# A change to a kernel

A Trainium2 kernel in Tile for eight cores. Each change is traced through the code before it is run; then its result is given, and at the end why.

## The inputs

From the reference program:

~~~python
kernel_name = 'mk_cond_resid_d4_seqx_r2_8e56ab'
~~~

The reference program's inputs, by name, type and shape, before any split over the cores:

~~~text
x: bfloat16 [2, 2048, 512]
cond_1024: bfloat16 [2, 512]
L0_cond_W1: bfloat16 [512, 512]
L0_cond_b1: bfloat16 [512]
L0_cond_W2: bfloat16 [512, 512]
L0_cond_b2: bfloat16 [512]
L1_cond_Wx: bfloat16 [512, 512]
L1_cond_Wh: bfloat16 [512, 512]
L1_cond_b: bfloat16 [512]
L2_cond_W_router: bfloat16 [8, 1024]
L2_cond_router_bias: bfloat16 [8]
L2_cond_s_w1: bfloat16 [2, 1024, 512]
L2_cond_s_w3: bfloat16 [2, 1024, 512]
L2_cond_s_w2: bfloat16 [2, 512, 1024]
L2_cond_r_w1: bfloat16 [8, 512, 512]
L2_cond_r_w2: bfloat16 [8, 512, 512]
L3_cond_W: bfloat16 [512, 1024]
L3_cond_b: bfloat16 [512]
L3_cond_alpha: bfloat16 [512]
~~~

## The kernel

This version passes the check below. Lines that stand in the diff are not repeated here, as marked.

~~~python
# ... lines 1 to 3 stand in the diff
from concourse import mybir
from concourse.libnrt import PhysicalAddress, get_dma_mask_from_physical, logical_to_physical_core_id
ACT = mybir.ActivationFunctionType
ALU = mybir.AluOpType
AX = mybir.AxisListType
BF = mybir.dt.bfloat16
F32 = mybir.dt.float32
I32 = mybir.dt.int32
ALLC = ("core_a", "core_b", "hbm")
L = 4
NCH = 512 // L
W1 = 10
N0, N1 = 12, 20
W3 = N0 + N1
HALO = W3 // L
C1 = NCH + HALO
# ... lines 20 to 36 stand in the diff
    out = outs[0]
    xf = ins["x"][:, :, :].flatten_outer_dims()
    GROUPS = [list(range(8))]
    ident_d = nc.inline_tensor(np.eye(128).astype(ml_dtypes.bfloat16), name="ident_c")
    pidt = np.zeros((8, 12), dtype=np.float32)
    pidt[0, :4] = pidt[4, :4] = 1.0
    pidt[:, 4:] = np.eye(8)
    pid_d = nc.inline_tensor(pidt, name="pid_c")
    tab = np.zeros((8, 20), dtype=np.float32)
    for e in range(8):
        tab[e, 0:e] = 1.0
        tab[e, 8:16] = np.arange(8)
        tab[e, 16] = e
        tab[e, 17] = e + 1
    tab_d = nc.inline_tensor(tab, name="tab_c")
    eps_d = nc.inline_tensor((1e-6 * np.arange(8, dtype=np.float32)).reshape(1, 8), name="eps_c")
    with tc.sbuf_pool(name="cst", bufs=1) as cst, tc.sbuf_pool(name="nat", bufs=1) as nat, \
         tc.sbuf_pool(name="work", bufs=2) as work:
        w0n = nat.tile([128, 2, 4, 512], BF, name="w0n", tag="a")
        for i, nm in enumerate(["L0_cond_W1", "L0_cond_W2"]):
            nc.scalar.dma_start(out=w0n[:, i, :, :], in_=ins[nm][:, :].rearrange("(j p) k -> p j k", p=128))
        ident = cst.tile([128, 128], BF, name="ident")
        nc.sync.dma_start(out=ident[:], in_=ident_d[:])
        vec = nat.tile([24, 128], BF, name="vec")
        for i, nm in enumerate(["L0_cond_b1", "L0_cond_b2", "L1_cond_b", "L3_cond_b", "L3_cond_alpha"]):
            nc.gpsimd.dma_start(out=vec[4 + 4 * i:8 + 4 * i, :], in_=ins[nm][:].rearrange("(k p) -> k p", p=128))
        tabs = cst.tile([8, 20], F32, name="tabs")
        nc.sync.dma_start(out=tabs[:], in_=tab_d[:])
        rb = ins["L2_cond_router_bias"][:]
        bcol = cst.tile([8, 1], BF, name="bcol")
        nc.sync.dma_start(out=bcol[:], in_=rb.unsqueeze(1))
        brow = cst.tile([8, 8], BF, name="brow")
        nc.sync.dma_start(out=brow[:], in_=rb.partition_broadcast(8))
        pid = nc.sync.partition_id()
        nc.sync.dma_start(out=vec[0:4, :], in_=ins["cond_1024"][bass.ds(pid // 4, 1), :].rearrange("a (k p) -> (a k) p", p=128))
        pidv = cst.tile([128, 12], F32, name="pidv")
        nc.sync.dma_start(out=pidv[:], in_=pid_d[bass.ds(pid, 1), :].rearrange("a b -> (a b)").partition_broadcast(128))
        xn = nat.tile([128, 5, 512], BF, name="xn", tag="c")
        halo0 = nc.sync.snap(nc.s_assert_within(pid * 512 - (pid > 0) * XH, 0, 3584))
# ... lines 76 to 89 stand in the diff
        nc.gpsimd.dma_start(out=wr[:], in_=ins["L2_cond_W_router"][:, :])
        every_s = cst.tile([128, 8, 3072], BF, name="every_s")
        every_r = cst.tile([128, 8, 4096], BF, name="every_r")
        x0 = cst.tile([128, 4, L, XCH], BF, name="x0")
        xw = cst.tile([128, 4, L, XCH], BF, name="xw")
        h1 = cst.tile([128, 4, L, C1], BF, name="h1")
# ... lines 96 to 103 stand in the diff
            V.tensor_scalar(gtm[:], brow[:], bcf[:], None, op0=ALU.is_gt)
            eqm = work.tile([8, 8], F32, name="eqm")
            V.scalar_tensor_tensor(eqm[:], brow[:], bcf[:], tabs[:, 0:8], op0=ALU.is_equal, op1=ALU.mult)
            V.tensor_tensor(gtm[:], gtm[:], eqm[:], op=ALU.add)
            rank = work.tile([8, 1], F32, name="rank")
            V.tensor_reduce(rank[:], gtm[:], axis=AX.X, op=ALU.add)
            perm = cst.tile([8, 8], BF, name="perm")
            V.tensor_scalar(perm[:], tabs[:, 8:16], rank[:], None, op0=ALU.is_equal)
            ecol = work.tile([8, 1], BF, name="ecol")
            V.tensor_copy(ecol[:], tabs[:, 16:17])
            po = psT.tile([1, 8], F32, name="po", tag="t")
            PE.matmul(po[:], ecol[:], perm[:], start=True, stop=True)
            osel = work.tile([1, 8], F32, name="osel")
            V.tensor_tensor(osel[:], po[:], pidv[0:1, 4:12], op=ALU.mult)
            mye = work.tile([1, 1], F32, name="mye")
            V.tensor_reduce(mye[:], osel[:], axis=AX.X, op=ALU.add)
            myi = cst.tile([1, 1], I32, name="myi")
            V.tensor_copy(myi[:], mye[:])
            my_e = nc.sync.value_load(myi[0:1, 0:1], min_val=0, max_val=7)
            rn = nat.tile([128, 2, 4, 512], BF, name="rn", tag="a")
            nc.sync.dma_start(out=rn[:, 0, :, :], in_=ins["L2_cond_r_w1"][bass.ds(my_e, 1), :, :].rearrange("e (j p) d -> p (e j) d", p=128))
            nc.sync.dma_start(out=rn[:, 1, :, :], in_=ins["L2_cond_r_w2"][bass.ds(my_e, 1), :, :].rearrange("e (j p) f -> p (e j) f", p=128))
            w3n = nat.tile([128, 4, 1024], BF, name="w3n")
            nc.sync.dma_start(out=w3n[:], in_=ins["L3_cond_W"][:, :].rearrange("(j p) k -> p j k", p=128))
            pv = psT.tile([128, 24], BF, name="pv", tag="t")
            PE.transpose(pv[:], vec[:], ident[:24, :24])
            vcol = cst.tile([128, 24], F32, name="vcol")
            V.tensor_copy(vcol[:], pv[:])
            qb = cst.tile([128, 4], BF, name="qb")
            V.tensor_copy(qb[:], pv[:, 0:4])
            w0t = nat.tile([128, 2, 4, 512], BF, name="w0t", tag="b")
            for i in range(2):
                for j in range(4):
                    pt = psT.tile([128, 4, 128], BF, name="pt", tag="t")
                    for k in range(4):
                        PE.transpose(pt[:, k, :], w0n[:, i, j, k * 128:(k + 1) * 128], ident[:])
                    dst = w0t[:, i, :, j * 128:(j + 1) * 128]
                    if j % 2 == 0:
                        V.tensor_copy(dst, pt[:])
                    else:
                        S.copy(dst, pt[:])
            def xpose(a):
                n = XH if a == 4 else 128
                c0 = 0 if a == 4 else XH // L + (128 // L) * a
                pt = psT.tile([128, 4, 128], BF, name="pt", tag="t")
                for k in range(4):
                    PE.transpose(pt[:, k, :n], xn[:n, a, k * 128:(k + 1) * 128], ident[:n, :n])
                for k in range(4):
                    src = pt[:, k, :n].rearrange("p (c o) -> p o c", o=L)
                    dst = x0[:, k, :, c0:c0 + n // L]
                    if k % 2 == 0:
                        V.tensor_copy(dst, src)
                    else:
                        S.copy(dst, src)
            def matvec(i, src):
                pu = psT.tile([128, 4], F32, name="pu", tag="t")
                for j in range(4):
                    for k in range(4):
                        PE.matmul(pu[:, j:j + 1], w0t[:, i, k, j * 128:(j + 1) * 128], src[:, k:k + 1], start=(k == 0), stop=(k == 3))
                return pu
            pu = matvec(0, qb)
            u0 = work.tile([128, 4], F32, name="u0")
            V.tensor_tensor(u0[:], pu[:], vcol[:, 4:8], op=ALU.add)
            sg0 = work.tile([128, 4], F32, name="sg0")
            S.activation(sg0[:], u0[:], ACT.Sigmoid)
            g0 = work.tile([128, 4], BF, name="g0")
            V.tensor_tensor(g0[:], u0[:], sg0[:], op=ALU.mult)
            pu2 = matvec(1, g0)
            u1 = work.tile([128, 4], F32, name="u1")
            V.tensor_tensor(u1[:], pu2[:], vcol[:, 8:12], op=ALU.add)
            gate = cst.tile([128, 4], F32, name="gate")
            S.activation(gate[:], u1[:], ACT.Sigmoid)
            V.tensor_scalar(gate[:], gate[:], 2.0, None, op0=ALU.add)
            for a in (4, 0, 1, 2, 3):
                xpose(a)
# ... lines 179 to 184 stand in the diff
                    for k in range(4):
                        PE.matmul(px[:], wx[:, k, m * 128:(m + 1) * 128], x0[:, k, 2 * hf:2 * hf + 2, :].rearrange("p o c -> p (o c)"), start=(k == 0), stop=(k == 3))
                    dst = xw[:, m, 2 * hf:2 * hf + 2, :].rearrange("p o c -> p (o c)")
                    if m % 2 == 0:
# ... lines 189 to 204 stand in the diff
                    pt = psT.tile([128, 4, 128], BF, name="pt", tag="t")
                    for j in range(4):
                        PE.transpose(pt[:, j, :], rn[:, i, j, k * 128:(k + 1) * 128], ident[:])
                    V.tensor_copy(mine_r[:, i, k, :].rearrange("p (j f) -> p j f", j=4), pt[:])
            inc_r = cc.remote_dma_broadcast_einops(every_r[:], mine_r[:].rearrange("p i k f -> p (i k f)"), remote_sem=cc.sems[1], repeat="R p f -> S p R f")
            cc.wait_inc(cc.sems[1], inc_r, acquire=[every_r[:]])
            state = [None, None]
            ent1 = []
            for s in range(W1 + L):
# ... lines 214 to 229 stand in the diff
                                PE.matmul(ps[:, m, :], wh[:, k, m * 128:(m + 1) * 128], state[g][:, k, :], start=False, stop=(m == 3 and k == 3))
                        S.activation(hn, ps[:], ACT.Tanh)
# ... lines 232 to 249 stand in the diff
            wrt = cst.tile([128, 8, 8], BF, name="wrt")
            pw = psT.tile([128, 8, 8], BF, name="pw", tag="t")
            for k in range(8):
                PE.transpose(pw[:, k, :], wr[:, k * 128:(k + 1) * 128], perm[:])
            V.tensor_copy(wrt[:], pw[:])
            pb = psT.tile([128, 8], F32, name="pb", tag="t")
            PE.matmul(pb[:], bcol[:, 0:1].broadcast_to([8, 128]), perm[:], start=True, stop=True)
            rbias = cst.tile([128, 8], F32, name="rbias")
            V.tensor_tensor(rbias[:], pb[:], epsv[:], op=ALU.subtract)
            pq = psT.tile([128, 8], F32, name="pq", tag="t")
            for k in range(4):
                PE.matmul(pq[:], qb[:, k:k + 1].broadcast_to([128, 128]), wrt[:, 4 + k, :], start=(k == 0), stop=(k == 3))
            qlog = cst.tile([128, 8], F32, name="qlog")
            V.tensor_copy(qlog[:], pq[:])
            w3t = cst.tile([128, 8, 512], BF, name="w3t")
            for k in range(8):
                pt = psT.tile([128, 4, 128], BF, name="pt", tag="t")
                for j in range(4):
# ... lines 268 to 282 stand in the diff
            pl = psB.tile([TB, NB, 8], F32, name="pl", tag="u")
            for b in range(NB):
                for k in range(4):
                    PE.matmul(pl[:, b, :], x2f[:, k, b * TB:(b + 1) * TB], wrt[:, k, :], start=(k == 0), stop=(k == 3))
            def rt(name):
                return work.tile([TB, NB, 8], F32, name=name, bufs=1)
            def rs(name):
                return work.tile([TB, NB], F32, name=name, bufs=1)
            def bc8(ap):
                return ap.unsqueeze(1).broadcast_to([TB, NB, 8])
            def bcl(t):
                return t[:].unsqueeze(2).broadcast_to([TB, NB, 8])
            lg = rt("lg")
            V.tensor_tensor(lg[:], pl[:], bc8(qlog[:TB, :]), op=ALU.add)
            sc = rt("sc")
            S.activation(sc[:], lg[:], ACT.Sigmoid)
            sl = rt("sl")
            V.tensor_tensor(sl[:], sc[:], bc8(rbias[:TB, :]), op=ALU.add)
            m1 = rs("m1")
            V.tensor_reduce(m1[:], sl[:], axis=AX.X, op=ALU.max)
            top = rt("top")
            V.tensor_tensor(top[:], sl[:], bcl(m1), op=ALU.is_ge)
            s2 = rt("s2")
            V.scalar_tensor_tensor(s2[:], top[:], -1e30, sl[:], op0=ALU.mult, op1=ALU.add)
            m2 = rs("m2")
            V.tensor_reduce(m2[:], s2[:], axis=AX.X, op=ALU.max)
            sel = rt("sel")
            V.tensor_tensor(sel[:], sl[:], bcl(m2), op=ALU.is_ge)
            gm = rt("gm")
            V.tensor_tensor(gm[:], sel[:], sc[:], op=ALU.mult)
            dn = rs("dn")
            V.tensor_reduce(dn[:], gm[:], axis=AX.X, op=ALU.add)
            hi = rs("hi")
            V.tensor_scalar(hi[:], dn[:], 1e-9, 0.5, op0=ALU.is_gt, op1=ALU.mult)
            low = rs("low")
            V.tensor_scalar(low[:], dn[:], 1e-9, 0.25, op0=ALU.is_le, op1=ALU.mult)
            rc = rs("rc")
            V.tensor_scalar(rc[:], dn[:], 1e-9, None, op0=ALU.add)
            V.reciprocal(rc[:], rc[:])
            V.tensor_tensor(rc[:], rc[:], hi[:], op=ALU.mult)
            V.tensor_tensor(gm[:], gm[:], bcl(rc), op=ALU.mult)
            V.tensor_tensor(sel[:], sel[:], bcl(low), op=ALU.mult)
            gb = work.tile([TB, NB, 8], BF, name="gb", bufs=1)
            V.tensor_tensor(gb[:], gm[:], sel[:], op=ALU.add)
            gts = cst.tile([8, L * C1], BF, name="gts")
            for b0 in range(0, NB, 4):
                pg = psB.tile([8, 4, TB], BF, name="pg", tag="v")
                for b in range(4):
                    PE.transpose(pg[:, b, :], gb[:, b0 + b, :], ident[:TB, :TB])
                V.tensor_copy(gts[:, b0 * TB:(b0 + 4) * TB], pg[:].rearrange("p b t -> p (b t)"))
            gmx = work.tile([8, 1], F32, name="gmx")
            V.tensor_reduce(gmx[:], gts[:], axis=AX.X, op=ALU.max)
            used = work.tile([8, 1], BF, name="used")
            V.tensor_scalar(used[:], gmx[:], 0.0, tabs[:, 17:18], op0=ALU.is_gt, op1=ALU.mult)
            pn = psB.tile([1, 8], BF, name="pn", tag="v")
            PE.transpose(pn[:], used[:], ident[:8, :8])
            nsf = work.tile([1, 1], F32, name="nsf")
# ... lines 340 to 430 stand in the diff
                phys = [logical_to_physical_core_id(arm.logical - rank + r, arm.node_id_4, trn_type="TRN2") for r in range(8)]
                masks = [get_dma_mask_from_physical(p, phys[0]) for p in phys]
                pa = PhysicalAddress.from_phys(phys[0], node_id=arm.node_id_4)
# ... lines 434 to 517 stand in the diff
~~~

## The check

Each version is built for the chip and then run in the instruction-level simulator with its race detector on. The run must end, and the outputs must be finite and agree with the reference within bounds. A version can fail by a data race, a semaphore race, a deadlock, NaN or inf, wrong values, a read of memory that it has not written, or a refusal by the build. The simulator fills memory that was never written with NaN and refuses most reads of bytes that still belong to an earlier tile. Tile gives a tile its slot at its first write; tiles of one tag take their slots in the order in which the code first writes them, while other ready work may be reordered; a deadlock over slots is found when the kernel is built.

## Change 1, to the kernel above

~~~diff
--- before.py
+++ after.py
@@ -1,3 +1,4 @@
+from contextlib import ExitStack
 import ml_dtypes
 import numpy as np
 import concourse.bass as bass
@@ -20,17 +21,11 @@
 PRE = -(-W1 // L)
 XCH = C1 + PRE
 XH = (HALO + PRE) * L
-CG = C1 // 2
-TH = L * CG
-GS = [CG - HALO, NCH - CG + HALO]
-GLO = [0, CG - HALO]
+N3 = NCH // 2
+CL = [0, N3 + HALO, C1]
 FIXED = 3
 def input_shard_spec():
-    return {
-        "L2_cond_s_w1": (None, ALLC, None),
-        "L2_cond_s_w3": (None, ALLC, None),
-        "L2_cond_s_w2": (None, None, ALLC),
-    }
+    return {}
 def kernel(tc, ins, outs):
     nc = tc.nc
     V, S, PE, G = nc.vector, nc.scalar, nc.tensor, nc.gpsimd
@@ -76,14 +71,14 @@
         nc.sync.dma_start(out=xn[:, 0:4, :], in_=xf[bass.ds(pid * 512, 512), :].rearrange("(a p) d -> p a d", p=128))
         nc.sync.dma_start(out=xn[0:XH, 4, :], in_=xf[bass.ds(halo0, XH), :])
         wx = nat.tile([128, 4, 512], BF, name="wx", tag="wx")
-        nc.scalar.dma_start(out=wx[:], in_=ins["L1_cond_Wx"][:, :].rearrange("(k p) m -> p k m", p=128))
-        wh = nat.tile([128, 4, 512], BF, name="wh", tag="wh")
-        nc.scalar.dma_start(out=wh[:], in_=ins["L1_cond_Wh"][:, :].rearrange("(k p) m -> p k m", p=128))
+        nc.sync.dma_start(out=wx[:], in_=ins["L1_cond_Wx"][:, :].rearrange("(k p) m -> p k m", p=128))
         sn = nat.tile([128, 2, 2, 512], BF, name="sn", tag="sn")
         for i, nm in enumerate(["L2_cond_s_w1", "L2_cond_s_w3"]):
-            nc.sync.dma_start(out=sn[:, :, i, :], in_=ins[nm][:, :, :].rearrange("e p d -> p e d"))
+            nc.sync.dma_start(out=sn[:, :, i, :], in_=ins[nm][:, bass.ds(pid * 128, 128), :].rearrange("e p d -> p e d"))
         s2n = nat.tile([128, 2, 4, 128], BF, name="s2n", tag="s2n")
-        nc.sync.dma_start(out=s2n[:].rearrange("p e j f -> p (e j) f"), in_=ins["L2_cond_s_w2"][:, :, :].rearrange("e (j p) f -> p (e j) f", p=128))
+        nc.sync.dma_start(out=s2n[:].rearrange("p e j f -> p (e j) f"), in_=ins["L2_cond_s_w2"][:, :, bass.ds(pid * 128, 128)].rearrange("e (j p) f -> p (e j) f", p=128))
+        wh = nat.tile([128, 4, 512], BF, name="wh", tag="wh")
+        nc.sync.dma_start(out=wh[:], in_=ins["L1_cond_Wh"][:, :].rearrange("(k p) m -> p k m", p=128))
         epsv = cst.tile([128, 8], F32, name="epsv")
         nc.gpsimd.dma_start(out=epsv[:], in_=eps_d[:, :].rearrange("a b -> (a b)").partition_broadcast(128))
         wr = nat.tile([8, 1024], BF, name="wr")
@@ -96,8 +91,13 @@
         first = cst.tile([128, 4], I32, name="first")
         V.tensor_copy(first[:], pidv[:, 0:4])
         stat = cst.tile([128, 24], F32, name="stat")
+        warm = cst.tile([128, 128], BF, name="warm")
+        G.memset(warm[:], 0.0)
         with tc.collective(replica_groups=GROUPS, shared_outs=[every_s[:], every_r[:]], sems=2) as cc, \
              tc.psum_pool(name="psA", bufs=2) as psA, tc.psum_pool(name="psT", bufs=2) as psT:
+            pt = psT.tile([128, 4, 128], BF, name="ptw", tag="t")
+            for _ in range(36):
+                PE.transpose(pt[:, 0, :], warm[:], warm[:])
             bcf = work.tile([8, 1], F32, name="bcf")
             V.tensor_copy(bcf[:], bcol[:])
             gtm = work.tile([8, 8], F32, name="gtm")
@@ -179,6 +179,16 @@
             for hf in (1, 0):
                 for k in range(4):
                     V.tensor_scalar(x0[:, k, 2 * hf:2 * hf + 2, :], x0[:, k, 2 * hf:2 * hf + 2, :], gate[:, k:k + 1], None, op0=ALU.mult)
+            mine_s = nat.tile([128, 6, 512], BF, name="mine_s", tag="d")
+            for e in range(2):
+                for i in range(3):
+                    pt = psT.tile([128, 4, 128], BF, name="pt", tag="t")
+                    for k in range(4):
+                        src = sn[:, e, i, k * 128:(k + 1) * 128] if i < 2 else s2n[:, e, k, :]
+                        PE.transpose(pt[:, k, :], src, ident[:])
+                    V.tensor_copy(mine_s[:, 3 * e + i, :].rearrange("p (k f) -> p k f", k=4), pt[:])
+            inc_s = cc.remote_dma_broadcast_einops(every_s[:], mine_s[:].rearrange("p a b -> p (a b)"), remote_sem=cc.sems[0], repeat="R p f -> S p R f")
+            cc.wait_inc(cc.sems[0], inc_s, acquire=[every_s[:]])
             for hf in (1, 0):
                 for m in range(4):
                     px = psT.tile([128, 2 * XCH], F32, name="px", tag="t")
@@ -189,16 +199,6 @@
                         V.tensor_scalar(dst, px[:], vcol[:, 12 + m:13 + m], None, op0=ALU.add)
                     else:
                         S.activation(dst, px[:], ACT.Identity, bias=vcol[:, 12 + m:13 + m])
-            mine_s = nat.tile([128, 6, 512], BF, name="mine_s", tag="c")
-            for e in range(2):
-                for i in range(3):
-                    pt = psT.tile([128, 4, 128], BF, name="pt", tag="t")
-                    for k in range(4):
-                        src = sn[:, e, i, k * 128:(k + 1) * 128] if i < 2 else s2n[:, e, k, :]
-                        PE.transpose(pt[:, k, :], src, ident[:])
-                    V.tensor_copy(mine_s[:, 3 * e + i, :].rearrange("p (k f) -> p k f", k=4), pt[:])
-            inc_s = cc.remote_dma_broadcast_einops(every_s[:], mine_s[:].rearrange("p a b -> p (a b)"), remote_sem=cc.sems[0], repeat="R p f -> S p R f")
-            cc.wait_inc(cc.sems[0], inc_s, acquire=[every_s[:]])
             mine_r = nat.tile([128, 2, 4, 512], BF, name="mine_r", tag="b")
             for i in range(2):
                 for k in range(4):
@@ -214,16 +214,16 @@
                 so = (s - W1) % L
                 jc = PRE + (s - W1) // L
                 for g in range(2):
-                    lo = g * CG
-                    xs = xw[:, :, so, jc + lo:jc + lo + CG]
+                    lo, n = CL[g], CL[g + 1] - CL[g]
+                    xs = xw[:, :, so, jc + lo:jc + lo + n]
                     if s >= W1:
-                        hn = h1[:, :, s - W1, lo:lo + CG]
+                        hn = h1[:, :, s - W1, lo:lo + n]
                     else:
-                        hn = work.tile([128, 4, CG], BF, name="hw%d" % g, tag="hw%d" % g)[:]
+                        hn = work.tile([128, 4, n], BF, name="hw%d" % g, tag="hw%d" % g)[:]
                     if s == 0:
                         S.activation(hn, xs, ACT.Tanh)
                     else:
-                        ps = psA.tile([128, 4, CG], F32, name="ps1%d" % g, tag="ps1%d" % g)
+                        ps = psA.tile([128, 4, n], F32, name="ps1%d" % g, tag="ps1%d" % g)
                         PE.matmul(ps[:], ident[:], xs, start=True, stop=False)
                         for m in range(4):
                             for k in range(4):
@@ -232,18 +232,20 @@
                     if g == 0 and s < W1 and so == L - 1:
                         V.copy_predicated(hn[:, :, HALO + (W1 - s - 1) // L], first[:], qb[:])
                     if s == W1 - 1:
-                        ent = cst.tile([128, 4, CG], BF, name="ent1%d" % g)
-                        V.tensor_copy(ent[:], hn)
+                        ent = cst.tile([128, 4, n], BF, name="ent1%d" % g)
+                        G.tensor_copy(ent[:], hn)
                         ent1.append(ent)
                     state[g] = hn
-            V.tensor_copy(stat[:, 0:4], ent1[0][:, :, HALO])
-            V.tensor_copy(stat[:, 4:8], h1[:, :, L - 1, C1 - 1])
+            G.tensor_copy(stat[:, 0:4], ent1[0][:, :, HALO])
+            G.tensor_copy(stat[:, 4:8], h1[:, :, L - 1, C1 - 1])
             df = nat.tile([128, 4, C1], F32, name="df", tag="wx")
-            V.memset(df[:], 0.0)
-            V.tensor_tensor(df[:, :, 1:CG], ent1[0][:, :, 1:CG], h1[:, :, L - 1, 0:CG - 1], op=ALU.subtract)
-            V.tensor_tensor(df[:, :, CG:C1], ent1[1][:], h1[:, :, L - 1, CG - 1:C1 - 1], op=ALU.subtract)
-            zc = work.tile([128, 4], F32, name="zc")
-            V.memset(zc[:], 0.0)
+            G.memset(df[:], 0.0)
+            for g in range(2):
+                lo, n = CL[g], CL[g + 1] - CL[g]
+                b = 1 - g
+                G.tensor_tensor(df[:, :, lo + b:lo + n], ent1[g][:, :, b:], h1[:, :, L - 1, lo + b - 1:lo + n - 1], op=ALU.subtract)
+            zc = cst.tile([128, 4], F32, name="zc")
+            G.memset(zc[:], 0.0)
             for c in range(HALO + 1):
                 V.copy_predicated(df[:, :, c], first[:], zc[:])
             V.tensor_reduce(stat[:, 16:17], df[:].rearrange("p a b -> p (a b)"), axis=AX.X, op=ALU.max, apply_absolute_value=True)
@@ -268,15 +270,89 @@
                     PE.transpose(pt[:, j, :], w3n[:, j, k * 128:(k + 1) * 128], ident[:])
                 V.tensor_copy(w3t[:, k, :].rearrange("p (j f) -> p j f", j=4), pt[:])
         x2 = h1
-        for hf in range(2):
-            cs = slice(hf * CG, (hf + 1) * CG)
+        for g in range(2):
+            lo, hi = CL[g], CL[g + 1]
             for k in range(4):
-                V.tensor_tensor(x2[:, k, :, cs], x0[:, k, :, PRE + hf * CG:PRE + (hf + 1) * CG], h1[:, k, :, cs], op=ALU.add)
+                V.tensor_tensor(x2[:, k, :, lo:hi], x0[:, k, :, PRE + lo:PRE + hi], h1[:, k, :, lo:hi], op=ALU.add)
         x3 = nat.tile([128, 4, L, C1], BF, name="x3", tag="c")
-        G.tensor_copy(x3[:, :, :, CG:], x2[:, :, :, CG:])
+        G.tensor_copy(x3[:], x2[:])
         zz = xw[:, :, :, 0:C1]
         h3 = x0[:, :, :, 0:NCH]
-        gath = [every_r[:, o, :].rearrange("p (r f) -> p r f", r=8) for o in range(L)]
+        gath = [every_s[:].rearrange("p r f -> p (r f)")[:, o * 4096:(o + 1) * 4096].rearrange("p (r f) -> p r f", r=8) for o in range(L)]
+        lk = cst.tile([128, 4], F32, name="lk")
+        G.tensor_scalar(lk[:], vcol[:, 20:24], -1.0, 1.0, op0=ALU.mult, op1=ALU.add)
+        leak = cst.tile([128, 4, N3], F32, name="leak")
+        G.tensor_copy(leak[:], lk[:].unsqueeze(2).broadcast_to([128, 4, N3]))
+        def r2(e, r, d):
+            o = 2048 + r * 512 + d * 128
+            return every_r[:, e, o:o + 128]
+        class Mix:
+            def __init__(self, g, acc, uv):
+                self.g, self.acc, self.uv = g, acc, uv
+                self.lo, self.hi = CL[g], CL[g + 1]
+                self.n = L * (self.hi - self.lo)
+                self.xs = [x2[:, k, :, self.lo:self.hi] for k in range(4)]
+            def v3(self, ap):
+                return ap.rearrange("p (o c) -> p o c", o=L)
+            def x3(self, d):
+                return x3[:, d, :, self.lo:self.hi]
+            def tmp(self, name, tag, **kw):
+                return work.tile([128, self.n], BF, name=name, tag=tag, **kw)
+            def shared(self, e, r, start):
+                b1, b3, b2 = (3 * e) * 512, (3 * e + 1) * 512, (3 * e + 2) * 512
+                pu, pv3 = self.uv()
+                for k in range(4):
+                    PE.matmul(self.v3(pu), every_s[:, r, b1 + k * 128:b1 + (k + 1) * 128], self.xs[k], start=(k == 0), stop=(k == 3))
+                for k in range(4):
+                    PE.matmul(self.v3(pv3), every_s[:, r, b3 + k * 128:b3 + (k + 1) * 128], self.xs[k], start=(k == 0), stop=(k == 3))
+                sg = self.tmp("sg", "sg")
+                S.activation(sg[:], pu, ACT.Sigmoid)
+                t1 = self.tmp("t1", "t1")
+                V.scalar_tensor_tensor(t1[:], pu, 0.5, sg[:], op0=ALU.mult, op1=ALU.mult)
+                hh = self.tmp("hh", "hh", bufs=3)
+                V.tensor_tensor(hh[:], t1[:], pv3, op=ALU.mult)
+                for d in range(4):
+                    PE.matmul(self.acc[d], every_s[:, r, b2 + d * 128:b2 + (d + 1) * 128], hh[:], start=start, stop=False)
+            def gate(self, e):
+                _, pg = self.uv()
+                PE.matmul(self.v3(pg), ident[:8, e:e + 1].broadcast_to([8, 128]), gts[:].rearrange("p (o c) -> p o c", o=L)[:, :, self.lo:self.hi], start=True, stop=True)
+                self.gbr = self.tmp("gbr", "gbr")
+                S.copy(self.gbr[:], pg)
+            def hidden(self, e, r, kw):
+                pu, _ = self.uv()
+                for k in range(4):
+                    PE.matmul(self.v3(pu), every_r[:, e, k * 512 + r * 128:k * 512 + (r + 1) * 128], self.xs[k], start=(k == 0), stop=(k == 3))
+                er = self.tmp("er", "sg")
+                S.activation(er[:], pu, ACT.Erf, scale=0.7071067811865476)
+                t2 = self.tmp("t2", "t1")
+                V.scalar_tensor_tensor(t2[:], er[:], 1.0, pu, op0=ALU.add, op1=ALU.mult)
+                hh = self.tmp("hh", **kw)
+                V.tensor_tensor(hh[:], t2[:], self.gbr[:], op=ALU.mult)
+                return hh
+            def expert(self, e, r, stop):
+                if r == 0:
+                    self.gate(e)
+                hh = self.hidden(e, r, dict(tag="hh", bufs=3))
+                for d in range(4):
+                    PE.matmul(self.acc[d], r2(e, r, d), hh[:], start=False, stop=stop)
+            def single(self, e):
+                self.gate(e)
+                hhs = [self.hidden(e, r, dict(tag="hw%d" % (r % 2))) for r in range(4)]
+                for d in range(4):
+                    _, pd = self.uv()
+                    for r in range(4):
+                        PE.matmul(pd, r2(e, r, d), hhs[r][:], start=(r == 0), stop=(r == 3))
+                    V.scalar_tensor_tensor(self.x3(d), self.v3(pd), 0.25, self.x3(d), op0=ALU.mult, op1=ALU.add)
+            def fold(self):
+                for d in range(4):
+                    V.scalar_tensor_tensor(self.x3(d), self.v3(self.acc[d]), 0.25, self.x3(d), op0=ALU.mult, op1=ALU.add)
+            def z(self):
+                for m in range(4):
+                    pz, _ = self.uv()
+                    for k in range(4):
+                        PE.matmul(self.v3(pz), w3t[:, 4 + k, m * 128:(m + 1) * 128], self.x3(k), start=(k == 0), stop=(k == 3))
+                    S.activation(zz[:, m, :, self.lo:self.hi], self.v3(pz), ACT.Identity, bias=vcol[:, 16 + m:17 + m])
+        TH0, TH1 = L * CL[1], L * (C1 - CL[1])
         with tc.psum_pool(name="acc", bufs=1) as accp, tc.psum_pool(name="psB", bufs=2) as psB:
             NB, TB = 8, L * C1 // 8
             x2f = x2[:].rearrange("p k o c -> p k (o c)")
@@ -340,91 +416,28 @@
             V.tensor_reduce(nsf[:], pn[:], axis=AX.X, op=ALU.max)
             nsi = cst.tile([1, 1], I32, name="nsi")
             V.tensor_copy(nsi[:], nsf[:])
-            def xhalf(hf):
-                return [x2[:, k, :, hf * CG:(hf + 1) * CG] for k in range(4)]
-            def x3half(d, hf):
-                return x3[:, d, :, hf * CG:(hf + 1) * CG]
-            def v3(ap):
-                return ap.rearrange("p (o c) -> p o c", o=L)
-            def new_acc():
-                return [accp.tile([128, TH], F32, name="acc%d" % d, tag="acc%d" % d) for d in range(4)]
-            def shared(acc, hf):
-                xs = xhalf(hf)
-                for e in range(2):
-                    for r in range(8):
-                        b1, b3, b2 = (3 * e) * 512, (3 * e + 1) * 512, (3 * e + 2) * 512
-                        pu = psB.tile([128, TH], F32, name="puu", tag="u")
-                        pv3 = psB.tile([128, TH], F32, name="pvv", tag="v")
-                        for k in range(4):
-                            PE.matmul(v3(pu[:]), every_s[:, r, b1 + k * 128:b1 + (k + 1) * 128], xs[k], start=(k == 0), stop=(k == 3))
-                        for k in range(4):
-                            PE.matmul(v3(pv3[:]), every_s[:, r, b3 + k * 128:b3 + (k + 1) * 128], xs[k], start=(k == 0), stop=(k == 3))
-                        sg = work.tile([128, TH], BF, name="sg")
-                        S.activation(sg[:], pu[:], ACT.Sigmoid)
-                        t1 = work.tile([128, TH], BF, name="t1")
-                        V.scalar_tensor_tensor(t1[:], pu[:], 0.5, sg[:], op0=ALU.mult, op1=ALU.mult)
-                        hh = work.tile([128, TH], BF, name="hh", bufs=3)
-                        V.tensor_tensor(hh[:], t1[:], pv3[:], op=ALU.mult)
-                        for d in range(4):
-                            PE.matmul(acc[d][:], every_s[:, r, b2 + d * 128:b2 + (d + 1) * 128], hh[:], start=(e == 0 and r == 0), stop=False)
-            def expert_hidden(hf, e, name):
-                xs = xhalf(hf)
-                pgb = psB.tile([128, TH], F32, name="pgb", tag="v")
-                PE.matmul(v3(pgb[:]), ident[:8, e:e + 1].broadcast_to([8, 128]), gts[:].rearrange("p (o c) -> p o c", o=L)[:, :, hf * CG:(hf + 1) * CG], start=True, stop=True)
-                gbr = work.tile([128, TH], BF, name="gbr")
-                S.copy(gbr[:], pgb[:])
-                for r in range(4):
-                    pu = psB.tile([128, TH], F32, name="puu", tag="u")
-                    for k in range(4):
-                        PE.matmul(v3(pu[:]), every_r[:, e, k * 512 + r * 128:k * 512 + (r + 1) * 128], xs[k], start=(k == 0), stop=(k == 3))
-                    er = work.tile([128, TH], BF, name="er", tag="sg")
-                    S.activation(er[:], pu[:], ACT.Erf, scale=0.7071067811865476)
-                    t2 = work.tile([128, TH], BF, name="t2", tag="t1")
-                    V.scalar_tensor_tensor(t2[:], er[:], 1.0, pu[:], op0=ALU.add, op1=ALU.mult)
-                    hh = work.tile([128, TH], BF, name=name, **(dict(bufs=3) if name == "hh" else dict(tag="hw%d" % (r % 2))))
-                    V.tensor_tensor(hh[:], t2[:], gbr[:], op=ALU.mult)
-                    yield r, hh
-            def r2(e, r, d):
-                o = 2048 + r * 512 + d * 128
-                return every_r[:, e, o:o + 128]
-            def expert(acc, hf, e, stop):
-                for r, hh in expert_hidden(hf, e, "hh"):
-                    for d in range(4):
-                        PE.matmul(acc[d][:], r2(e, r, d), hh[:], start=False, stop=(stop and r == 3))
-            def fold(acc, hf, base):
-                for d in range(4):
-                    V.scalar_tensor_tensor(x3half(d, hf), v3(acc[d][:]), 0.25, base(d), op0=ALU.mult, op1=ALU.add)
-            acc = new_acc()
-            shared(acc, 0)
-            for e in range(FIXED):
-                expert(acc, 0, e, e == FIXED - 1)
-            fold(acc, 0, lambda d: xhalf(0)[d])
-            acc = new_acc()
-            shared(acc, 1)
+            def uv0():
+                u = psB.tile([128, TH0], F32, name="puu", tag="u")
+                v = psB.tile([128, TH0], F32, name="pvv", tag="v")
+                return u[:], v[:]
+            acc = [accp.tile([128, TH0], F32, name="acc%d" % d)[:] for d in range(4)]
+            mix = Mix(0, acc, uv0)
+            for e in range(2):
+                for r in range(8):
+                    mix.shared(e, r, e == 0 and r == 0)
             nslots = nc.values_load(nsi[0:1, 0:1], min_val=0, max_val=8)
             def more(e):
                 with tc.If(nslots > e):
-                    for hf in range(2):
-                        hhs = [hh for _, hh in expert_hidden(hf, e, "hx")]
-                        for d in range(4):
-                            pd = psB.tile([128, TH], F32, name="pd", tag="v")
-                            for r in range(4):
-                                PE.matmul(pd[:], r2(e, r, d), hhs[r][:], start=(r == 0), stop=(r == 3))
-                            V.scalar_tensor_tensor(x3half(d, hf), v3(pd[:]), 0.25, x3half(d, hf), op0=ALU.mult, op1=ALU.add)
+                    for g in range(2):
+                        Mix(g, None, uv0).single(e)
                     if e < 7:
                         more(e + 1)
             more(FIXED)
-            def zhalf(hf):
-                for m in range(4):
-                    pz = psB.tile([128, TH], F32, name="pz", tag="u")
-                    for k in range(4):
-                        PE.matmul(v3(pz[:]), w3t[:, 4 + k, m * 128:(m + 1) * 128], x3half(k, hf), start=(k == 0), stop=(k == 3))
-                    S.activation(zz[:, m, :, hf * CG:(hf + 1) * CG], v3(pz[:]), ACT.Identity, bias=vcol[:, 16 + m:17 + m])
-            zhalf(0)
             for e in range(FIXED):
-                expert(acc, 1, e, e == FIXED - 1)
-            fold(acc, 1, lambda d: x3half(d, 1))
-            zhalf(1)
+                for r in range(4):
+                    mix.expert(e, r, e == FIXED - 1 and r == 3)
+            mix.fold()
+            mix.z()
         def to_rank0(cc, dst, src, sem):
             for arm in tc.SwitchCoreId([mybir.EngineType.Pool], n=256):
                 rank = arm.logical % 8
@@ -434,84 +447,112 @@
                 cc.remote_dma(dst[:, rank, :], src, remote_sem=sem, pid=pa.pnc, routing_id=pa.rid, dma_engine_mask=masks[rank])
                 if rank == 0:
                     cc.wait_inc(sem, sum(bin(m).count("1") for m in masks), acquire=[dst])
-        with tc.collective(replica_groups=GROUPS, shared_outs=[every_r[:]], sems=L) as cc, \
-             tc.psum_pool(name="psC", bufs=1) as psC, tc.psum_pool(name="psO", bufs=2) as psO:
-            lk = cst.tile([128, 4], F32, name="lk")
-            V.tensor_scalar(lk[:], vcol[:, 20:24], -1.0, 1.0, op0=ALU.mult, op1=ALU.add)
-            leak = cst.tile([128, 4, max(GS)], F32, name="leak")
-            V.tensor_copy(leak[:], lk[:].unsqueeze(2).broadcast_to([128, 4, max(GS)]))
-            st = [None, None]
-            gz = h1
-            WC = NCH + (N0 - 1) // L
-            for g in range(2):
-                lo, hi = ((0, CG), (CG, WC))[g]
-                for o in range(L):
-                    S.activation(gz[:, :, o, lo:hi], zz[:, :, o, lo:hi], ACT.Sigmoid)
-                    V.tensor_tensor(gz[:, :, o, lo:hi], gz[:, :, o, lo:hi], x3[:, :, o, lo:hi], op=ALU.mult)
-                lo, n = GLO[g], GS[g]
-                hs = None
-                for s in range(N0):
-                    so, ic = s % L, s // L
-                    hn = [work.tile([128, 2, n], BF, name="hs%d%d" % (g, a)) for a in range(2)]
-                    for m in range(4):
-                        src = gz[:, m, so, ic + lo:ic + lo + n]
-                        if hs is not None:
-                            u = work.tile([128, n], BF, name="u%d%d" % (g, m), bufs=1)
-                            V.scalar_tensor_tensor(u[:], hs[m // 2][:, m % 2, :], lk[:, m:m + 1], src, op0=ALU.mult, op1=ALU.add)
-                            src = u[:]
-                        S.activation(hn[m // 2][:, m % 2, :], src, ACT.Tanh)
-                    if g == 0 and (s + 1) % L == 0:
-                        c = (W3 - s - 1) // L
-                        for a in range(2):
-                            V.copy_predicated(hn[a][:, :, c], first[:, 0:2], qb[:, 2 * a:2 * a + 2])
-                    hs = hn
-                st[g] = [t[:] for t in hs]
-            ent3 = []
+        gz = h1
+        ent3 = [None] * 4
+        cc = None
+        ots = [None] * L
+        es = ExitStack()
+        def recur(g, psC, psO):
+            nonlocal cc
+            lo = g * N3
+            WC = N3 + (N0 - 1) // L
+            for o in range(L):
+                b = CL[1] if g else 0
+                e = lo + WC if g else CL[1]
+                S.activation(gz[:, :, o, b:e], zz[:, :, o, b:e], ACT.Sigmoid)
+                V.tensor_tensor(gz[:, :, o, b:e], gz[:, :, o, b:e], x3[:, :, o, b:e], op=ALU.mult)
+            hs = None
+            for s in range(N0):
+                so, ic = s % L, s // L
+                hn = [work.tile([128, 2, N3], BF, name="hs%d%d" % (g, a)) for a in range(2)]
+                for m in range(4):
+                    src = gz[:, m, so, ic + lo:ic + lo + N3]
+                    if hs is not None:
+                        u = work.tile([128, N3], BF, name="u%d%d" % (g, m), bufs=1)
+                        V.scalar_tensor_tensor(u[:], hs[m // 2][:, m % 2, :], lk[:, m:m + 1], src, op0=ALU.mult, op1=ALU.add)
+                        src = u[:]
+                    S.activation(hn[m // 2][:, m % 2, :], src, ACT.Tanh)
+                if g == 0 and (s + 1) % L == 0:
+                    c = (W3 - s - 1) // L
+                    for a in range(2):
+                        V.copy_predicated(hn[a][:, :, c], first[:, 0:2], qb[:, 2 * a:2 * a + 2])
+                hs = hn
+                yield
+            st = [t[:] for t in hs]
             for s in range(N0, W3 + L):
                 so, ic = s % L, s // L
-                for g in range(2):
-                    lo, n = GLO[g], GS[g]
-                    pss = []
-                    for a in range(2):
-                        ps = psC.tile([128, 2, n], F32, name="ps%d%d" % (g, a))
-                        PE.matmul(ps[:], ident[:], zz[:, 2 * a:2 * a + 2, so, ic + lo:ic + lo + n], start=True, stop=False)
-                        pss.append(ps)
-                    for kk in range(2):
-                        for m in range(4):
-                            for k in (2 * kk, 2 * kk + 1):
-                                PE.matmul(pss[m // 2][:, m % 2, :], w3t[:, k, m * 128:(m + 1) * 128], st[g][kk][:, k % 2, :], start=False, stop=(k == 3 and m % 2 == 1))
-                    new = []
-                    for a in range(2):
-                        hl = work.tile([128, 2, n], BF, name="hl%d%d" % (g, a), bufs=1)
-                        G.tensor_tensor(hl[:], st[g][a], leak[:, 2 * a:2 * a + 2, :n], op=ALU.mult)
-                        gg = work.tile([128, 2, n], BF, name="gg%d%d" % (g, a), bufs=1)
-                        S.activation(gg[:], pss[a][:], ACT.Sigmoid)
-                        tt = work.tile([128, 2, n], BF, name="tt%d%d" % (g, a), bufs=1)
-                        V.tensor_tensor(tt[:], gg[:], x3[:, 2 * a:2 * a + 2, so, ic + lo:ic + lo + n], op=ALU.mult)
-                        uu = work.tile([128, 2, n], BF, name="uu%d%d" % (g, a), bufs=1)
-                        V.tensor_tensor(uu[:], tt[:], hl[:], op=ALU.add)
-                        if s >= W3:
-                            hn = h3[:, 2 * a:2 * a + 2, s - W3, lo:lo + n]
-                        else:
-                            hn = work.tile([128, 2, n], BF, name="hs%d%d" % (g, a))[:]
-                        S.activation(hn, uu[:], ACT.Tanh)
-                        if g == 0 and (s + 1) % L == 0 and s < W3:
-                            V.copy_predicated(hn[:, :, (W3 - s - 1) // L], first[:, 0:2], qb[:, 2 * a:2 * a + 2])
-                        if s == W3 - 1:
-                            ent = cst.tile([128, 2, n], BF, name="ent3%d%d" % (g, a))
-                            V.tensor_copy(ent[:], hn)
-                            ent3.append(ent)
-                        new.append(hn)
-                    st[g] = new
+                pss = []
+                for a in range(2):
+                    ps = psC.tile([128, 2, N3], F32, name="ps%d%d" % (g, a))
+                    PE.matmul(ps[:], ident[:], zz[:, 2 * a:2 * a + 2, so, ic + lo:ic + lo + N3], start=True, stop=False)
+                    pss.append(ps)
+                for kk in range(2):
+                    for m in range(4):
+                        for k in (2 * kk, 2 * kk + 1):
+                            PE.matmul(pss[m // 2][:, m % 2, :], w3t[:, k, m * 128:(m + 1) * 128], st[kk][:, k % 2, :], start=False, stop=(k == 3 and m % 2 == 1))
+                new = []
+                for a in range(2):
+                    hl = work.tile([128, 2, N3], BF, name="hl%d%d" % (g, a), bufs=1)
+                    G.tensor_tensor(hl[:], st[a], leak[:, 2 * a:2 * a + 2, :], op=ALU.mult)
+                    gg = work.tile([128, 2, N3], BF, name="gg%d%d" % (g, a), bufs=1)
+                    S.activation(gg[:], pss[a][:], ACT.Sigmoid)
+                    tt = work.tile([128, 2, N3], BF, name="tt%d%d" % (g, a), bufs=1)
+                    V.tensor_tensor(tt[:], gg[:], x3[:, 2 * a:2 * a + 2, so, ic + lo:ic + lo + N3], op=ALU.mult)
+                    uu = work.tile([128, 2, N3], BF, name="uu%d%d" % (g, a), bufs=1)
+                    V.tensor_tensor(uu[:], tt[:], hl[:], op=ALU.add)
+                    if s >= W3:
+                        hn = h3[:, 2 * a:2 * a + 2, s - W3, lo:lo + N3]
+                    else:
+                        hn = work.tile([128, 2, N3], BF, name="hs%d%d" % (g, a))[:]
+                    S.activation(hn, uu[:], ACT.Tanh)
+                    if g == 0 and (s + 1) % L == 0 and s < W3:
+                        V.copy_predicated(hn[:, :, (W3 - s - 1) // L], first[:, 0:2], qb[:, 2 * a:2 * a + 2])
+                    if s == W3 - 1:
+                        ent = cst.tile([128, 2, N3], BF, name="ent3%d%d" % (g, a))
+                        G.tensor_copy(ent[:], hn)
+                        ent3[2 * g + a] = ent
+                    new.append(hn)
+                st = new
                 if s >= W3:
                     o = s - W3
-                    ot = nat.tile([128, 4, NCH], BF, name="ot", tag="s2n")
-                    V.tensor_tensor(ot[:], x3[:, :, o, HALO:], h3[:, :, o, :], op=ALU.add)
+                    if cc is None:
+                        cc = es.enter_context(tc.collective(replica_groups=GROUPS, shared_outs=[every_s[:]], sems=2 * L))
+                    pl = slice(lo, lo + N3)
+                    if g == 0:
+                        ots[o] = nat.tile([128, 4, NCH], BF, name="ot%d" % o, tag="ot%d" % o)
+                    ot = ots[o]
+                    V.tensor_tensor(ot[:, :, pl], x3[:, :, o, HALO + lo:HALO + lo + N3], h3[:, :, o, pl], op=ALU.add)
                     po = psO.tile([128, 4, 128], BF, name="po")
+                    hi = lo + N3
                     for k in range(4):
-                        PE.transpose(po[:, k, :], ot[:, k, :], ident[:])
-                    on = nat.tile([128, 512], BF, name="on", tag=("sn", "wh")[o % 2])
-                    V.tensor_copy(on[:], po[:].rearrange("p k f -> p (k f)"))
-                    to_rank0(cc, gath[o], on[:], cc.sems[o])
+                        PE.transpose(po[:hi, k, :], ot[:, k, :hi], ident[:])
+                    on = nat.tile([128, 512], BF, name="on%d%d" % (g, o), tag="on%d%d" % (g, o % 2))
+                    V.tensor_copy(on[pl, :], po[pl, :, :].rearrange("p k f -> p (k f)"))
+                    sem = cc.sems[L * g + o]
+                    to_rank0(cc, gath[o][pl], on[pl, :], sem)
                     ov = out[:, :, :].flatten_outer_dims().rearrange("(r c o) d -> c o r d", r=8, o=L)
-                    nc.sync.dma_start(out=ov[:, o, :, :], in_=gath[o])
+                    nc.sync.dma_start(out=ov[pl, o, :, :], in_=gath[o][pl])
+                yield
+        with es, tc.psum_pool(name="psO", bufs=1) as psO:
+            with tc.psum_pool(name="psC", bufs=1) as psC, tc.psum_pool(name="accB", bufs=1) as accp, tc.psum_pool(name="psU", bufs=3) as psU:
+                def uv1():
+                    t = psU.tile([128, 2, TH1], F32, name="puv")
+                    return t[:, 0, :], t[:, 1, :]
+                acc2 = [accp.tile([128, 2, TH1], F32, name="accb%d" % d) for d in range(2)]
+                mix = Mix(1, [acc2[d // 2][:, d % 2, :] for d in range(4)], uv1)
+                jobs = [(mix.shared, (e, r, e == 0 and r == 0)) for e in range(2) for r in range(8)]
+                jobs += [(mix.expert, (e, r, e == FIXED - 1 and r == 3)) for e in range(FIXED) for r in range(4)]
+                steps = recur(0, psC, psO)
+                total, done = W3 + L, 0
+                for i, (fn, args) in enumerate(jobs):
+                    fn(*args)
+                    while done < total * (i + 1) // len(jobs):
+                        next(steps)
+                        done += 1
+                for _ in steps:
+                    pass
+                mix.fold()
+                mix.z()
+            with tc.psum_pool(name="psD", bufs=1) as psD:
+                for _ in recur(1, psD, psO):
+                    pass
~~~

### Trace

1. Hunks in order.
- Constants: CG, TH, GS, GLO go; N3 = 64, CL = [0, 72, 136]. The shard spec becomes {}.
- Loads: wx and wh move to the sync queue; sn and s2n are sliced by `pid * 128`.
- `warm` plus 36 transposes into a psT tile, tag "t".
- mine_s moves before the px loop, tag "c" becomes "d".
- Layer 1 groups become 72 and 64 columns; some copies move to GpSimd.
- x3 is copied whole; gath moves from every_r to every_s; class Mix replaces the closures.
- psB phase: only group 0 is finished there.
- Last phase: generator `recur`, interleaved with Mix(1), pools psO, psC, accB, psU, then psD; 2*L semaphores; sends of half the partitions.

2. Derived numbers: HALO = 8, C1 = 136, PRE = 3, XCH = 139, TH0 = 4*72 = 288, TH1 = 4*64 = 256.

3. Sliced loads. With no sharding, `ins[nm][:, bass.ds(pid * 128, 128), :]` takes the 128 rows that the eight-way split gave each core. s_w2 is sliced in its last axis likewise. At pid 7 the end is 1024 = 8*128. The shapes match `sn[:, :, i, :]` and s2n.

4. Warm-up. Is `warm` written before PE reads it? `G.memset(warm[:], 0.0)` writes all of it. The tile ptw is never read, and later "t" tiles follow it in order. Closed.

5. mine_s earlier. It reads sn, s2n and ident, all loaded, and has its own tag "d". The px loop does not touch it. `acquire=[every_s[:]]` still stands before the readers of every_s.

6. Layer 1. ps1 holds 4*72*4 = 1152 B, under one bank; psA takes 4 banks and psT 2. The identity matmul opens the whole tile with start=True and the rest add, so the bits hold. df for group 0: `1:72` takes ent1[0] columns 1..71 (71) against h1 0..70 (71). Group 1: 72..135 against h1 71..134, 64 each. All GpSimd operands are in SBUF.

7. SBUF total by tags.
- cst: every_s 49152 + every_r 65536 + x0 4448 + xw 4448 + h1 4352 + w3t 8192 + the rest about 5.6 kB, about 141760.
- nat: a, b and w3n 24576, c 5120, d 6144, wx/wh/sn 12288, s2n and wr 4096, vec 256, ot 4096, on 4096, in all 60672.
- work: about 17660.

The sum is about 220100, below the 229376 active bytes but above 212992. The earlier version, by the same count, has nat 55552 and about 214500 in all, also above 212992, and it builds. So the 208 KiB figure is not the limit of this build, or the count is too high. Growth is about 5.5 kB; a refusal stays possible but does not follow.

8. PSUM banks. Group 0 phase: acc 4 + psB u and v 2 each = 8. Last phase: psO 1 + psC 2 + accB 2 + psU 3 = 8. Then psO 1 + psD 2. All fit. puv is [128, 2, 256] F32 = 2048 B, and acc2 also 2048 B: each is exactly one bank holding two halves.

9. puv with two groups in a bank. pu runs k = 0..3 to the end before pv starts with start=True. The clear takes bits, not data, and pu gets no more matmuls. PE against a reader in that bank is one tile, which Tile serializes. Sound.

10. acc2 with two groups in a bank. `mix = Mix(1, [acc2[d // 2][:, d % 2, :] for d in range(4)], uv1)`: d = 0 and 1 share a bank, as do 2 and 3. The first job is shared(0, 0, True), running `PE.matmul(self.acc[d], ..., hh[:], start=start, stop=False)` for d = 0..3.
- d = 0, start=True: the bank's bits clear, columns 0..255 are written and their bits set.
- d = 1, start=True: the Trainium skill's PSUM page says a first matmul clears the bits of the whole 2 KiB bank on the quadrants written. So bits 0..255 clear again, the data stays, and 256..511 are set.
- d = 2 and d = 3 repeat this in the second bank.

Second job, shared(0, 1, False): d = 0 finds its bits clear and overwrites. The (e=0, r=0) term of d = 0 is gone. d = 1 finds its bits set and adds. d = 2 loses its term as d = 0 did; d = 3 keeps its own.

Middle job (e=1, r=3) and last job (expert 2, r=3, stop=True): bits are set, all add. So d = 0 and d = 2 miss one of sixteen shared-expert chunks for every column of group 1. Could an earlier identity matmul or memset save it? None touches acc2. Nothing closes this.

11. Reach of the loss. `mix.fold()` puts acc*0.25 into x3 columns 72..135 for d = 0 and 2. z then reads x3, gz reads it, and the output adds `x3[:, :, o, HALO + lo:...]`. On a chip, about half the tokens get an error in half their channels, finite and the same on every schedule.

12. The rest of group 1. gz aliases x2: recur(0) writes columns 0..71 only, while Mix(1) reads 72..135. recur(0) reads x3 and zz up to column 8+64 = 72, done by group 0. recur(1) needs gz 64..129: 64..71 are from group 0 and 72..129 its own. h3 writes x0, whose last reader was the x2 sum.

13. every_s as gather target. `jobs` puts 16 shared steps first; the collective is entered at s = 32, the 33rd step, after job i = 25. Experts read every_r. So every_s has no later reader when the collective opens.

14. Sends. `cc.sems[L * g + o]` gives eight distinct semaphores, and the halves 0..63 and 64..127 are disjoint. The out DMA covers the same half. ot's first half is written in g = 0, before g = 1 transposes all 128 columns.

15. Weighing. Step 10 is certain on every schedule; the space total is only possible. Whether the lost chunk clears the unknown bound is the main doubt, as the factor 0.25 and the residual soften it. The forecast is finite wrong values in the second group's columns.

Verdict before the run: it gives wrong values (chance of passing: 17 in 100).

### Result

The version was refused by the build.

~~~text
AssertionError: matmul output free dimension mismatch: expected 256 (rhs free dimension), but got 288
~~~

## Trying a fix

The message says that the matmul output has 288 free elements and its right-hand operand 256. `uv0` makes tiles of `TH0 = 4 * 72 = 288` columns. `more` runs `Mix(g, None, uv0).single(e)` for both groups, and group 1 has `self.n = 4 * 64 = 256`: `gate` pairs a [128, 4, 72] output with a [8, 4, 64] slice of `gts`. `hidden` and the `pd` product in `single` repeat it. The change set this off by making the groups unequal. A repair can cut every scratch view to `self.n`; doing so where `Mix` stores `uv` covers all uses. The separate fault of step 10 lies behind the refusal and is mended too: one zero-weight matmul opens each whole bank of `acc2`, all later ones add, and the bank's last one stops.

~~~diff
--- before.py
+++ after.py
@@ -292,4 +292,5 @@
                 self.lo, self.hi = CL[g], CL[g + 1]
                 self.n = L * (self.hi - self.lo)
+                self.uv = lambda: [t[:, :self.n] for t in uv()]
                 self.xs = [x2[:, k, :, self.lo:self.hi] for k in range(4)]
             def v3(self, ap):
@@ -335,5 +336,5 @@
                 hh = self.hidden(e, r, dict(tag="hh", bufs=3))
                 for d in range(4):
-                    PE.matmul(self.acc[d], r2(e, r, d), hh[:], start=False, stop=stop)
+                    PE.matmul(self.acc[d], r2(e, r, d), hh[:], start=False, stop=(stop and (self.g == 0 or d % 2 == 1)))
             def single(self, e):
                 self.gate(e)
@@ -540,6 +541,8 @@
                     return t[:, 0, :], t[:, 1, :]
                 acc2 = [accp.tile([128, 2, TH1], F32, name="accb%d" % d) for d in range(2)]
+                for t in acc2:
+                    PE.matmul(t[:].rearrange("p a b -> p (a b)"), warm[:], w3t[:, 0, :], start=True, stop=False)
                 mix = Mix(1, [acc2[d // 2][:, d % 2, :] for d in range(4)], uv1)
-                jobs = [(mix.shared, (e, r, e == 0 and r == 0)) for e in range(2) for r in range(8)]
+                jobs = [(mix.shared, (e, r, False)) for e in range(2) for r in range(8)]
                 jobs += [(mix.expert, (e, r, e == FIXED - 1 and r == 3)) for e in range(FIXED) for r in range(4)]
                 steps = recur(0, psC, psO)
~~~

Group 1 now gets 256-column views and group 0 keeps 288, so the shapes agree in every `Mix` method. Each `acc2` bank opens once with zeros over 512 columns, and both halves add from there, so no term is lost. No tile or bank is added. What stays open lies behind the refusal: the collective entered inside the generator while pools are open, the scratch tiles that `gate` never writes, and the SBUF total. A pass is about even. Chance of passing: 52 in 100.

The patched version was refused by the build.

~~~text
ValueError: Not enough space for pool "work" with 17.25 kb per partition, max_allocated=0 in MemoryType.SB. There was 10.15625 kb per partition left
Pool allocated at kernel.py:49
~~~

### A second try, on top of the first

The run shows no matmul mismatch; the first fault is gone, and a space fault it hid now shows. Pool `work` needs 17.25 kb per partition, 17664 B, and 10.15625 kb, 10400 B, are left beside `cst` and `nat`: 7264 B short. That is the outcome step 7 left possible. The change gave `mine_s` its own tag "d" of 6144 B, and `ot` and `on` four slots of 1024 B each. A repair can share slots of dead tiles. `xn` has its last reader in `xpose`, before `mine_s`, so tag "c" holds both: 6144 saved, 1024 added. `sn` and `wh` are dead before any `on` is written, so two tags serve `on` and save 4096 B. Together 9216 B come free. `ot` stays, since four of them live at once.

~~~diff
--- before.py
+++ after.py
@@ -180,5 +180,5 @@
                 for k in range(4):
                     V.tensor_scalar(x0[:, k, 2 * hf:2 * hf + 2, :], x0[:, k, 2 * hf:2 * hf + 2, :], gate[:, k:k + 1], None, op0=ALU.mult)
-            mine_s = nat.tile([128, 6, 512], BF, name="mine_s", tag="d")
+            mine_s = nat.tile([128, 6, 512], BF, name="mine_s", tag="c")
             for e in range(2):
                 for i in range(3):
@@ -528,5 +528,5 @@
                     for k in range(4):
                         PE.transpose(po[:hi, k, :], ot[:, k, :hi], ident[:])
-                    on = nat.tile([128, 512], BF, name="on%d%d" % (g, o), tag="on%d%d" % (g, o % 2))
+                    on = nat.tile([128, 512], BF, name="on%d%d" % (g, o), tag=("sn", "wh")[o % 2])
                     V.tensor_copy(on[pl, :], po[pl, :, :].rearrange("p k f -> p (k f)"))
                     sem = cc.sems[L * g + o]
~~~

After the patch 10400 + 9216 = 19616 B stand against 17664 B for `work`, so 1952 B remain. First writes run `xn`, `mine_s`, `x3` on "c", and `sn` or `wh` before every `on`, so no slot waits on a later tile. The new waits are for sends already issued. What the space fault may still hide is a fault of the run itself: the sends of half the partitions, the late collective, or the values. A pass is somewhat likelier than not. Chance of passing: 66 in 100.

The patched version passed the check.

The pass confirms that all tiles now fit and that both groups' views match; the patched version was not run on a chip. It cures the fault for the check. The zero matmuls for step 10 were never tested alone. Given up are separate slots: `x3` again waits for the send of `mine_s`, and each `on` slot now serves both groups. Not every new wait is for a send, as the second try had it: `mine_s` waits for the transposes that read `xn`, and the first `on` of each tag waits for the last PE reads of `sn` or `wh`. Slicing where `uv0` returns would have been another place, if `uv0` were given the group's width.

## Why change 1 failed

The rule, output free size equal to rhs free size, comes from the build. Before the change, equal halves let one width, TH, serve both groups, inside `tc.If` as well. The runs showed a second rule: the pools held together must fit what the build gives, and about 208 KiB agrees with its figures. Before the change `mine_s`, `ot` and `on` took slots of tiles already dead, which kept the total below that.

On a chip. The build refuses this version, so no program exists and nothing reaches a chip.

The trace in hindsight. No step visited `Mix(g, None, uv0).single(e)`. Step 1 recorded "only group 0 is finished there", and step 8 summed the psB banks without asking which group used them. Setting TH0 = 288 beside TH1 = 256, both in step 2, at that call would have shown the mismatch.

Step 10's finding follows from the bank-wide clear on the Trainium skill's PSUM page, but no run tested its effect: the build refused the failing version, and the first try already carried the mend. The patched version clears each bank once, before either half adds. Step 11 understates the reach of that loss: `z` sums over all four `self.x3(k)` for every m, so zz, and through it h3 and the output, would be off in all channels of those tokens, not in half of them.

Step 7 is false on the earlier version and on the growth. Of its two readings of the 208 KiB figure, only the second holds: its count of the earlier version was too high. The earlier nat total is 47360, not 55552: `ot` and `on` reused the tags s2n, sn and wh. Growth in nat is 13312 bytes, and the old total is about 206800, below 212992. The claim that the old kernel also exceeded that figure falls. The step's own sum of 220100, set against 212992, would have forecast the second refusal. By the same count the patched version stands at about 210900.

To carry over. When a change splits columns into unequal groups, take every call that hands one group's buffer allocator to another group and compare the output width with the rhs width, inside `tc.If` bodies as well. When it gives tiles new tags, recount the pools of both versions tag by tag before dismissing a size limit.
